# One-hot table look-ups regrouped into two-field units over paired PSUM banks, with the gram clear removed and two late gathers paused

A Trainium2 kernel in raw Bass, reviewed for correctness before it was run.

## The reference

~~~python
import numpy as np
import jax
import jax.numpy as jnp
def _softmax(x, axis=-1):
    return jax.nn.softmax(x, axis=axis)
def _gelu(x):
    return jax.nn.gelu(x, approximate=True)
def _silu(x):
    return jax.nn.silu(x)
def _sigmoid(x):
    return jax.nn.sigmoid(x)
def _layernorm(x, axis=-1, eps=1e-05):
    m = jnp.mean(x, axis=axis, keepdims=True)
    v = jnp.var(x, axis=axis, keepdims=True)
    return (x - m) / jnp.sqrt(v + eps)
def _scatter_add(tgt, idx, src, axis=0):
    return tgt.at[idx].add(src)
def _segment_sum(src, seg, n):
    return jax.ops.segment_sum(src, seg, n)
kernel_name = 'mk_dlrm_tower_d1_rec_r8_6b107f'
def setup_inputs(seed: int=0):
    np.random.seed(seed)
    _w = jnp.asarray
    def _rec_inputs():
        import jax
        import jax.numpy as jnp
        _tk = jax.random.key(seed)
        ids = jnp.stack([jax.random.randint(jax.random.fold_in(_tk, 200 + f), (512,), 0, v, jnp.int32) for f, v in enumerate([125000, 12500, 1000, 12500, 1000, 1250, 1000, 12500, 1250, 1250, 12500, 1250, 1250, 1000, 1000, 1250, 1250, 1000, 1000, 12500, 1250, 12500, 12500, 1000, 1000, 1250])], axis=1)
        tbl_0 = 0.05 * jax.random.normal(jax.random.fold_in(_tk, 500 + 0), (125000, 128), jnp.float32)
        tbl_1 = 0.05 * jax.random.normal(jax.random.fold_in(_tk, 500 + 1), (12500, 128), jnp.float32)
        tbl_2 = 0.05 * jax.random.normal(jax.random.fold_in(_tk, 500 + 2), (1000, 128), jnp.float32)
        tbl_3 = 0.05 * jax.random.normal(jax.random.fold_in(_tk, 500 + 3), (12500, 128), jnp.float32)
        tbl_4 = 0.05 * jax.random.normal(jax.random.fold_in(_tk, 500 + 4), (1000, 128), jnp.float32)
        tbl_5 = 0.05 * jax.random.normal(jax.random.fold_in(_tk, 500 + 5), (1250, 128), jnp.float32)
        tbl_6 = 0.05 * jax.random.normal(jax.random.fold_in(_tk, 500 + 6), (1000, 128), jnp.float32)
        tbl_7 = 0.05 * jax.random.normal(jax.random.fold_in(_tk, 500 + 7), (12500, 128), jnp.float32)
        tbl_8 = 0.05 * jax.random.normal(jax.random.fold_in(_tk, 500 + 8), (1250, 128), jnp.float32)
        tbl_9 = 0.05 * jax.random.normal(jax.random.fold_in(_tk, 500 + 9), (1250, 128), jnp.float32)
        tbl_10 = 0.05 * jax.random.normal(jax.random.fold_in(_tk, 500 + 10), (12500, 128), jnp.float32)
        tbl_11 = 0.05 * jax.random.normal(jax.random.fold_in(_tk, 500 + 11), (1250, 128), jnp.float32)
        tbl_12 = 0.05 * jax.random.normal(jax.random.fold_in(_tk, 500 + 12), (1250, 128), jnp.float32)
        tbl_13 = 0.05 * jax.random.normal(jax.random.fold_in(_tk, 500 + 13), (1000, 128), jnp.float32)
        tbl_14 = 0.05 * jax.random.normal(jax.random.fold_in(_tk, 500 + 14), (1000, 128), jnp.float32)
        tbl_15 = 0.05 * jax.random.normal(jax.random.fold_in(_tk, 500 + 15), (1250, 128), jnp.float32)
        tbl_16 = 0.05 * jax.random.normal(jax.random.fold_in(_tk, 500 + 16), (1250, 128), jnp.float32)
        tbl_17 = 0.05 * jax.random.normal(jax.random.fold_in(_tk, 500 + 17), (1000, 128), jnp.float32)
        tbl_18 = 0.05 * jax.random.normal(jax.random.fold_in(_tk, 500 + 18), (1000, 128), jnp.float32)
        tbl_19 = 0.05 * jax.random.normal(jax.random.fold_in(_tk, 500 + 19), (12500, 128), jnp.float32)
        tbl_20 = 0.05 * jax.random.normal(jax.random.fold_in(_tk, 500 + 20), (1250, 128), jnp.float32)
        tbl_21 = 0.05 * jax.random.normal(jax.random.fold_in(_tk, 500 + 21), (12500, 128), jnp.float32)
        tbl_22 = 0.05 * jax.random.normal(jax.random.fold_in(_tk, 500 + 22), (12500, 128), jnp.float32)
        tbl_23 = 0.05 * jax.random.normal(jax.random.fold_in(_tk, 500 + 23), (1000, 128), jnp.float32)
        tbl_24 = 0.05 * jax.random.normal(jax.random.fold_in(_tk, 500 + 24), (1000, 128), jnp.float32)
        tbl_25 = 0.05 * jax.random.normal(jax.random.fold_in(_tk, 500 + 25), (1250, 128), jnp.float32)
        _rk = jax.random.fold_in(_tk, 7)
        r_dense_features = -0.000520686 + 1.00062 * jax.random.normal(jax.random.fold_in(_rk, 101), (512, 128), jnp.float32)
        W_top1 = 0.0405887 * jax.random.normal(jax.random.fold_in(_tk, 801), (607, 512), jnp.float32)
        W_top2 = 0.0441942 * jax.random.normal(jax.random.fold_in(_tk, 802), (512, 256), jnp.float32)
        W_top3 = 0.0625 * jax.random.normal(jax.random.fold_in(_tk, 803), (256, 1), jnp.float32)
        b_top1 = jnp.zeros((512,), jnp.float32)
        b_top2 = jnp.zeros((256,), jnp.float32)
        return (r_dense_features, ids, tbl_0, tbl_1, tbl_2, tbl_3, tbl_4, tbl_5, tbl_6, tbl_7, tbl_8, tbl_9, tbl_10, tbl_11, tbl_12, tbl_13, tbl_14, tbl_15, tbl_16, tbl_17, tbl_18, tbl_19, tbl_20, tbl_21, tbl_22, tbl_23, tbl_24, tbl_25, W_top1, b_top1, W_top2, b_top2, W_top3)
    r_dense_features, ids, tbl_0, tbl_1, tbl_2, tbl_3, tbl_4, tbl_5, tbl_6, tbl_7, tbl_8, tbl_9, tbl_10, tbl_11, tbl_12, tbl_13, tbl_14, tbl_15, tbl_16, tbl_17, tbl_18, tbl_19, tbl_20, tbl_21, tbl_22, tbl_23, tbl_24, tbl_25, W_top1, b_top1, W_top2, b_top2, W_top3 = _rec_inputs()
    def _L0_rec_setup():
        import jax, jax.numpy as jnp
        import numpy as np
        B, F, D = (2048, 26, 128)
        key = jax.random.key(seed)
        k1, k2 = jax.random.split(key)
        dense_features = jax.random.normal(k1, (B, D), dtype=jnp.float32)
        sparse_values = jax.random.normal(k2, (B, F, D), dtype=jnp.float32)
        return {'dense_features': dense_features, 'sparse_values': sparse_values}
    _L0_rec_all = _L0_rec_setup()
    _L0_rec_in = {k: v for k, v in _L0_rec_all.items() if k in ()}
    del _L0_rec_all
    return {'r_dense_features': r_dense_features, 'ids': ids, 'tbl_0': tbl_0, 'tbl_1': tbl_1, 'tbl_2': tbl_2, 'tbl_3': tbl_3, 'tbl_4': tbl_4, 'tbl_5': tbl_5, 'tbl_6': tbl_6, 'tbl_7': tbl_7, 'tbl_8': tbl_8, 'tbl_9': tbl_9, 'tbl_10': tbl_10, 'tbl_11': tbl_11, 'tbl_12': tbl_12, 'tbl_13': tbl_13, 'tbl_14': tbl_14, 'tbl_15': tbl_15, 'tbl_16': tbl_16, 'tbl_17': tbl_17, 'tbl_18': tbl_18, 'tbl_19': tbl_19, 'tbl_20': tbl_20, 'tbl_21': tbl_21, 'tbl_22': tbl_22, 'tbl_23': tbl_23, 'tbl_24': tbl_24, 'tbl_25': tbl_25, 'W_top1': W_top1, 'b_top1': b_top1, 'W_top2': W_top2, 'b_top2': b_top2, 'W_top3': W_top3}
def reference(r_dense_features, ids, tbl_0, tbl_1, tbl_2, tbl_3, tbl_4, tbl_5, tbl_6, tbl_7, tbl_8, tbl_9, tbl_10, tbl_11, tbl_12, tbl_13, tbl_14, tbl_15, tbl_16, tbl_17, tbl_18, tbl_19, tbl_20, tbl_21, tbl_22, tbl_23, tbl_24, tbl_25, W_top1, b_top1, W_top2, b_top2, W_top3):
    import jax
    import jax.numpy as jnp
    def _L0_rec_ref(dense_features, sparse_values):
        import jax, jax.numpy as jnp
        import numpy as np
        B, F, D = (2048, 26, 128)
        sd = jnp.einsum('bfd,bd->bf', sparse_values, dense_features)
        ss = jnp.einsum('bfd,bgd->bfg', sparse_values, sparse_values)
        iu, ju = jnp.triu_indices(F, k=1)
        pairs = ss[:, iu, ju]
        return jnp.concatenate([dense_features, sd, pairs], axis=1)
    e = jnp.stack([tbl_0[ids[:, 0]], tbl_1[ids[:, 1]], tbl_2[ids[:, 2]], tbl_3[ids[:, 3]], tbl_4[ids[:, 4]], tbl_5[ids[:, 5]], tbl_6[ids[:, 6]], tbl_7[ids[:, 7]], tbl_8[ids[:, 8]], tbl_9[ids[:, 9]], tbl_10[ids[:, 10]], tbl_11[ids[:, 11]], tbl_12[ids[:, 12]], tbl_13[ids[:, 13]], tbl_14[ids[:, 14]], tbl_15[ids[:, 15]], tbl_16[ids[:, 16]], tbl_17[ids[:, 17]], tbl_18[ids[:, 18]], tbl_19[ids[:, 19]], tbl_20[ids[:, 20]], tbl_21[ids[:, 21]], tbl_22[ids[:, 22]], tbl_23[ids[:, 23]], tbl_24[ids[:, 24]], tbl_25[ids[:, 25]]], axis=1)
    z = _L0_rec_ref(r_dense_features, e)
    z = z.reshape(z.shape[0], -1)
    h = jnp.concatenate([z, r_dense_features], axis=1)
    h = jnp.maximum(h @ W_top1 + b_top1, 0.0)
    h = jnp.maximum(h @ W_top2 + b_top2, 0.0)
    y = h @ W_top3
    return y
_drawn_inputs = setup_inputs
def setup_inputs(seed=0):
    import zlib
    import numpy as np
    out = dict(_drawn_inputs(seed))
    spreads = {'b_top1': (0.0, 0.1), 'b_top2': (0.0, 0.1)}
    factors = {}
    for name, (base, spread) in spreads.items():
        noise = np.random.default_rng([zlib.crc32(name.encode()), seed]).standard_normal(out[name].shape)
        drawn = base * np.exp(spread * noise) if base else spread * noise
        out[name] = jnp.asarray(drawn.astype(out[name].dtype))
    for name, factor in factors.items():
        out[name] = (out[name] * factor).astype(out[name].dtype)
    return out
~~~

## The kernel before

This version passed the check below.

~~~python
from contextlib import ExitStack
import numpy as np
import concourse.bass as bass
from concourse import mybir
F32 = mybir.dt.float32
F32R = mybir.dt.float32r
I32 = mybir.dt.int32
I16 = mybir.dt.int16
ALU = mybir.AluOpType
ACT = mybir.ActivationFunctionType
P = 128
BATCH, DIM, FIELDS = 512, 128, 26
TILES = BATCH // P
SLOTS = FIELDS + 1
HALF = (SLOTS - 1) // 2
ETS = SLOTS + 1
H1, H2 = 512, 256
ONEHOT = [2, 4, 6, 13, 14, 17, 18, 23, 24, 5, 8, 9]
CHUNKS = [8, 8, 8, 8, 8, 8, 8, 8, 8, 10, 10, 10]
NOH = len(ONEHOT)
CH_MAX = max(CHUNKS)
ROW_COLS = sum(sorted(set(CHUNKS)))
ROWS_AT = {8: 0, 10: 8}
GATHERED = [f for f in range(FIELDS) if f not in ONEHOT]
FIXED = 1 + NOH
GROUP = [4, 4, 3, 3]
GROUPS = len(GROUP)
GROUP_AT = [sum(GROUP[:i]) for i in range(GROUPS + 1)]
assert GROUP_AT[-1] == len(GATHERED) and SLOTS % 2 == 1
RAWS = 3
TURN_BANKS = 3
PARTS = 8
ACT_CH = [1, 1, 2, 1, 1, 2, 1, 1, 2, 1, 2, 2]
DVE_CH = [n - m for n, m in zip(CHUNKS, ACT_CH)]
NEAR = SLOTS - HALF
ZCH = 3
ZF = SLOTS // ZCH
ZK = ZF * HALF
AHEAD = ZF + HALF
BLK = 32
QUADS = P // BLK
NT1, NT2 = H1 // P, H2 // P
def slot_fields():
    return [0] + [1 + f for f in ONEHOT] + [1 + f for f in GATHERED]
def w1_pair_rows():
    of = slot_fields()
    rows = []
    for f in range(SLOTS):
        for step in range(1, HALF + 1):
            a, b = sorted((of[f], of[(f + step) % SLOTS]))
            if a == 0:
                rows.append(DIM + b - 1)
            else:
                i, j = a - 1, b - 1
                rows.append(DIM + FIELDS + i * FIELDS - i * (i + 1) // 2 + j - i - 1)
    return rows
def dlrm_tower(nc, ids, ids_oh, dense_t, oh_tables, tables, w1_pairs, w1_dense, w2, w3, b1, b2, ident, rows, out):
    ctx = ExitStack()
    with ctx:
        def sb(name, shape, dt=F32):
            return ctx.enter_context(nc.sbuf_tensor(name, shape, dt))
        def psum(name, shape):
            return ctx.enter_context(nc.psum_tensor(name, shape, F32))
        def sem(name):
            return ctx.enter_context(nc.semaphore(name))
        ids_sb = sb("ids_sb", [P, TILES * FIELDS], I32)
        ids_bc = sb("ids_bc", [P, NOH, BATCH], I16)
        ident_sb = sb("ident_sb", [P, P])
        rows_sb = sb("rows_sb", [P, 2 * ROW_COLS + 1])
        raw = sb("raw", [P, RAWS, CH_MAX * DIM])
        hi = sb("hi", [P, 2, CH_MAX * DIM], F32R)
        lo = sb("lo", [P, 2, CH_MAX * DIM], F32R)
        onehot = sb("onehot", [P, 2, CH_MAX, BATCH], F32R)
        dist = sb("dist", [P, BATCH])
        vecs = sb("vecs", [P, BATCH, ETS])
        dense = sb("dense", [P, BATCH])
        got = sb("got", [P, TILES, len(GATHERED), DIM])
        zfull = sb("zfull", [P, SLOTS + HALF, BLK])
        pairs = sb("pairs", [P, SLOTS, HALF])
        zt = sb("zt", [ZK, ZCH, P])
        w1p_sb = sb("w1p_sb", [ZK, ZCH, H1])
        w1d_sb = sb("w1d_sb", [P, 2, H1])
        w2_sb = sb("w2_sb", [P, NT1, H2])
        w3_sb = sb("w3_sb", [P, NT2])
        b1_sb = sb("b1_sb", [P, NT1])
        b2_sb = sb("b2_sb", [P, NT2])
        h1 = sb("h1", [P, NT1, P])
        h2 = sb("h2", [P, NT2, BATCH])
        y_sb = sb("y_sb", [P, TILES])
        turn_ps = [psum(f"turn_ps{i}", [P, 512]) for i in range(TURN_BANKS)]
        gram_ps = psum("gram_ps", [P, BLK, BLK])
        zt_ps = psum("zt_ps", [P, 512])
        h1_ps = [psum(f"h1_ps{i}", [P, 512]) for i in range(2)]
        h1_at = [h1_ps] * (TILES - 1) + [turn_ps[1:3]]
        h2_at = [[banks[m][:, 0:P] for m in range(NT2)] for banks in h1_at]
        y_ps = zt_ps[:, ZCH * P:ZCH * P + TILES]
        zt0_ps = turn_ps[0][0:ZK, 0:P]
        ids_in = sem("ids_in")
        rows_in = sem("rows_in")
        bc_in = [sem(f"bc_in{j}") for j in range(NOH)]
        table_in = [sem(f"table_in{j}") for j in range(NOH)]
        table0_in = sem("table0_in")
        ident_in = sem("ident_in")
        dense_in = sem("dense_in")
        weights_in = sem("weights_in")
        dense_moved = sem("dense_moved")
        gathered = [[sem(f"gathered{t}_{i}") for i in range(GROUPS)] for t in range(TILES)]
        hi_ready = sem("hi_ready")
        lo_ready = sem("lo_ready")
        oh_dve = sem("oh_dve")
        dist_ready = sem("dist_ready")
        oh_act = sem("oh_act")
        looked_up = sem("looked_up")
        fixed_ready = sem("fixed_ready")
        turned = sem("turned")
        vecs_moved = sem("vecs_moved")
        gram_cleared = sem("gram_cleared")
        gram_done = sem("gram_done")
        z_ready = sem("z_ready")
        near_ready = sem("near_ready")
        pairs_ready = sem("pairs_ready")
        zt_done = sem("zt_done")
        zt_ready = sem("zt_ready")
        zt0_ready = sem("zt0_ready")
        w1_summed = sem("w1_summed")
        h1_done = sem("h1_done")
        h1a_ready = sem("h1a_ready")
        h1b_ready = sem("h1b_ready")
        h2_done = sem("h2_done")
        h2_ready = sem("h2_ready")
        h2_far_ready = sem("h2_far_ready")
        y_done = sem("y_done")
        y_ready = sem("y_ready")
        out_done = sem("out_done")
        def walk(f0, f1):
            z = zfull[:]
            return bass.AP(z.tensor, z.offset + BLK + (BLK + 1) * f0, [z.ap[0], [BLK + 1, f1 - f0], [BLK, HALF]])
        def width(j):
            return CHUNKS[j] * DIM
        def row_col(j, c):
            return ROWS_AT[CHUNKS[j]] + c
        block = ctx.enter_context(nc.Block())
        @block.sync
        def _(sp):
            half = width(0) // 2
            sp.dma_start(ids_sb[:], ids).then_inc(ids_in, 16)
            sp.dma_start(raw[:, 0, 0:half], oh_tables[0][:, 0:half]).then_inc(table0_in, 16)
            sp.dma_start(raw[:, 0, half:width(0)], oh_tables[0][:, half:]).then_inc(table_in[0], 16)
            for j in range(1, NOH):
                sp.dma_start(ids_bc[:, j, :], ids_oh[j:j + 1, :].to_broadcast([P, BATCH])).then_inc(bc_in[j], 16)
                if j >= RAWS:
                    sp.wait_ge(lo_ready, j - RAWS + 1)
                sp.dma_start(raw[:, j % RAWS, 0:width(j)], oh_tables[j]).then_inc(table_in[j], 16)
                if j == 1:
                    sp.dma_start(ident_sb[:], ident).then_inc(ident_in, 16)
            sp.dma_start(dense[:], dense_t).then_inc(dense_in, 16)
            for there, here in ((w1p_sb, w1_pairs), (w1d_sb, w1_dense), (w2_sb, w2), (w3_sb, w3), (b1_sb, b1), (b2_sb, b2)):
                sp.dma_start(there[:], here).then_inc(weights_in, 16)
            sp.wait_ge(y_ready, 1)
            sp.dma_start(out, y_sb[:]).then_inc(out_done, 16)
            sp.wait_ge(out_done, 16)
        @block.gpsimd
        def _(pool):
            pool.wait_ge(ids_in, 16)
            for t in range(TILES):
                for i, k in ((i, k) for i in range(GROUPS) for k in range(GROUP_AT[i], GROUP_AT[i + 1])):
                    at = t * FIELDS + GATHERED[k]
                    nc.gpsimd.indirect_dma_start(
                        out=got[:, t, k, :], out_offset=None, in_=tables[k],
                        in_offset=bass.IndirectOffsetOnAxis(ap=ids_sb[:, at:at + 1], axis=0),
                    ).then_inc(gathered[t][i], 16)
        @block.scalar
        def _(act):
            half = width(0) // 2
            act.dma_start(rows_sb[:], rows).then_inc(rows_in, 16)
            act.dma_start(ids_bc[:, 0, :], ids_oh[0:1, :].to_broadcast([P, BATCH])).then_inc(bc_in[0], 16)
            def split(j):
                if j >= 2:
                    act.wait_ge(looked_up, j - 1)
                if j == 0:
                    act.wait_ge(table0_in, 16)
                    nc.scalar.activation(hi[:, 0, 0:half], raw[:, 0, 0:half], ACT.Copy).then_inc(hi_ready, 1)
                    act.wait_ge(table_in[0], 16)
                    nc.scalar.activation(hi[:, 0, half:width(0)], raw[:, 0, half:width(0)], ACT.Copy).then_inc(hi_ready, 1)
                else:
                    act.wait_ge(table_in[j], 16)
                    nc.scalar.activation(hi[:, j % 2, 0:width(j)], raw[:, j % RAWS, 0:width(j)], ACT.Copy).then_inc(hi_ready, 1)
            def mark(j):
                if j == 0:
                    act.wait_ge(rows_in, 16)
                act.wait_ge(bc_in[j], 16)
                for c in range(DVE_CH[j], CHUNKS[j]):
                    n = sum(CHUNKS[i] - DVE_CH[i] for i in range(j)) + c - DVE_CH[j]
                    if n > 0:
                        act.wait_ge(oh_act, n)
                    at = ROW_COLS + row_col(j, c)
                    nc.scalar.activation(dist[:], ids_bc[:, j, :], ACT.Square, bias=rows_sb[:, at:at + 1]
                                         ).then_inc(dist_ready, 1)
                    act.wait_ge(dist_ready, n + 1)
                    nc.scalar.activation(onehot[:, j % 2, c, :], dist[:], ACT.Relu,
                                         bias=rows_sb[:, 2 * ROW_COLS:], scale=-1.0).then_inc(oh_act, 1)
            def move_looked_up(j):
                act.wait_ge(looked_up, j + 1)
                nc.scalar.activation(vecs[:, :, 1 + j], h1_ps[j % 2][:, 0:BATCH], ACT.Copy).then_inc(fixed_ready, 1)
            def move_group(t, i):
                act.wait_ge(turned, GROUPS * t + i + 1)
                nc.scalar.activation(
                    vecs[:, t * P:(t + 1) * P, FIXED + GROUP_AT[i]:FIXED + GROUP_AT[i + 1]],
                    turn_ps[(GROUPS * t + i) % TURN_BANKS][:, 0:GROUP[i] * P].rearrange("d (s b) -> d b s", s=GROUP[i]),
                    ACT.Copy).then_inc(vecs_moved, 1)
            def relu_h1a(t):
                act.wait_ge(h1_done, 2 * t + 1)
                for n in range(NT1 // 2):
                    nc.scalar.activation(h1[:, n, :], h1_at[t][0][:, n * P:(n + 1) * P], ACT.Relu,
                                         bias=b1_sb[:, n:n + 1]).then_inc(h1a_ready, 1)
            def relu_h2(t):
                act.wait_ge(h2_done, NT2 * t + 1)
                nc.scalar.activation(h2[:, 0, t * P:(t + 1) * P], h2_at[t][0], ACT.Relu, bias=b2_sb[:, 0:1]).then_inc(h2_ready, 1)
            def near_pairs(t):
                act.wait_ge(z_ready, 2 * t + 1)
                if t > 0:
                    act.wait_ge(zt_done, t)
                nc.scalar.activation(pairs[:, 0:NEAR, :], walk(0, NEAR), ACT.Copy).then_inc(near_ready, 1)
            split(0)
            mark(0)
            split(1)
            mark(1)
            move_looked_up(0)
            split(2)
            mark(2)
            move_looked_up(1)
            move_group(0, 0)
            split(3)
            mark(3)
            move_looked_up(2)
            split(4)
            mark(4)
            move_looked_up(3)
            move_group(0, 1)
            split(5)
            mark(5)
            move_looked_up(4)
            move_group(0, 2)
            split(6)
            mark(6)
            move_looked_up(5)
            split(7)
            mark(7)
            move_looked_up(6)
            move_group(0, 3)
            split(8)
            mark(8)
            move_looked_up(7)
            move_group(1, 0)
            split(9)
            mark(9)
            move_looked_up(8)
            split(10)
            mark(10)
            move_looked_up(9)
            move_group(1, 1)
            split(11)
            mark(11)
            move_looked_up(10)
            move_group(1, 2)
            move_looked_up(11)
            move_group(1, 3)
            act.wait_ge(weights_in, 6 * 16)
            move_group(2, 0)
            near_pairs(0)
            relu_h1a(0)
            move_group(2, 1)
            near_pairs(1)
            relu_h2(0)
            move_group(2, 2)
            move_group(2, 3)
            relu_h1a(1)
            move_group(3, 0)
            near_pairs(2)
            move_group(3, 1)
            relu_h2(1)
            move_group(3, 2)
            move_group(3, 3)
            relu_h1a(2)
            act.wait_ge(z_ready, 2 * (TILES - 1) + 1)
            act.wait_ge(zt_done, TILES - 1)
            nc.scalar.activation(pairs[:, 0:ZF, :], walk(0, ZF), ACT.Copy).then_inc(near_ready, 1)
            act.wait_ge(z_ready, 2 * (TILES - 1) + 2)
            nc.scalar.activation(pairs[:, ZF:NEAR, :], walk(ZF, NEAR), ACT.Copy).then_inc(near_ready, 1)
            act.wait_ge(zt_done, TILES)
            nc.scalar.activation(zt[:, 0, :], zt0_ps, ACT.Copy).then_inc(zt0_ready, 1)
            relu_h2(2)
            relu_h1a(TILES - 1)
            relu_h2(TILES - 1)
            act.wait_ge(y_done, 1)
            nc.scalar.activation(y_sb[:], y_ps, ACT.Copy).then_inc(y_ready, 1)
        @block.vector
        def _(dve):
            nc.vector.memset(gram_ps[:], 0.0).then_inc(gram_cleared, 1)
            dve.wait_ge(rows_in, 16)
            for j in range(NOH):
                dve.wait_ge(bc_in[j], 16)
                if j >= 2:
                    dve.wait_ge(looked_up, j - 1)
                for c in range(DVE_CH[j]):
                    r = row_col(j, c)
                    nc.vector.tensor_scalar(onehot[:, j % 2, c, :], ids_bc[:, j, :], rows_sb[:, r:r + 1], None,
                                            ALU.is_equal).then_inc(oh_dve, 1)
                    if c == (3 if j > 0 else DVE_CH[0] - 1):
                        dve.wait_ge(hi_ready, j + 2)
                        nc.vector.tensor_tensor(lo[:, j % 2, 0:width(j)], raw[:, j % RAWS, 0:width(j)],
                                                hi[:, j % 2, 0:width(j)], ALU.subtract).then_inc(lo_ready, 1)
            dve.wait_ge(dense_in, 16)
            nc.vector.tensor_copy(vecs[:, :, 0], dense[:]).then_inc(dense_moved, 1)
            dve.wait_ge(weights_in, 6 * 16)
            nc.vector.tensor_tensor(w1d_sb[:, 0, :], w1d_sb[:, 0, :], w1d_sb[:, 1, :], ALU.add).then_inc(w1_summed, 1)
            def pair_products(t):
                dve.wait_ge(gram_done, t + 1)
                if t > 0:
                    dve.wait_ge(near_ready, t)
                    dve.wait_ge(pairs_ready, t)
                nc.vector.transpose(zfull[:, 0:SLOTS, :], gram_ps[:, :, 0:SLOTS].rearrange("q b g -> q g b")
                                    ).then_inc(z_ready, 1)
                nc.vector.transpose(zfull[:, SLOTS:, :], gram_ps[:, :, 0:HALF].rearrange("q b g -> q g b")
                                    ).then_inc(z_ready, 1)
                dve.wait_ge(z_ready, 2 * t + 2)
                if t > 0:
                    dve.wait_ge(zt_done, t)
                nc.vector.tensor_copy(pairs[:, NEAR:, :], walk(NEAR, SLOTS)).then_inc(pairs_ready, 1)
            def zt_copy(t):
                dve.wait_ge(zt_done, t + 1)
                if t > 0:
                    dve.wait_ge(h1_done, 2 * t)
                nc.vector.tensor_copy(zt[:].rearrange("k c b -> k (c b)"), zt_ps[0:ZK, 0:ZCH * P]
                                      ).then_inc(zt_ready, 1)
            def relu_h1b(t):
                dve.wait_ge(h1_done, 2 * t + 2)
                if t > 0:
                    dve.wait_ge(h2_done, NT2 * t)
                for n in range(NT1 // 2, NT1):
                    m = n - NT1 // 2
                    nc.vector.tensor_scalar(h1[:, n, :], h1_at[t][1][:, m * P:(m + 1) * P], b1_sb[:, n:n + 1], 0.0,
                                            ALU.add, ALU.max).then_inc(h1b_ready, 1)
            def relu_h2_far(t):
                dve.wait_ge(h2_done, NT2 * t + 2)
                nc.vector.tensor_scalar(h2[:, 1, t * P:(t + 1) * P], h2_at[t][1], b2_sb[:, 1:2], 0.0, ALU.add, ALU.max
                                        ).then_inc(h2_far_ready, 1)
            pair_products(0)
            zt_copy(0)
            relu_h1b(0)
            pair_products(1)
            relu_h2_far(0)
            zt_copy(1)
            relu_h1b(1)
            pair_products(2)
            relu_h2_far(1)
            zt_copy(2)
            relu_h1b(2)
            dve.wait_ge(gram_done, TILES)
            dve.wait_ge(near_ready, TILES - 1)
            dve.wait_ge(pairs_ready, TILES - 1)
            for row, g0, g1 in ((0, 0, AHEAD), (AHEAD, AHEAD, SLOTS), (SLOTS, 0, HALF)):
                nc.vector.transpose(zfull[:, row:row + g1 - g0, :], gram_ps[:, :, g0:g1].rearrange("q b g -> q g b")
                                    ).then_inc(z_ready, 1)
            dve.wait_ge(z_ready, 2 * (TILES - 1) + 3)
            dve.wait_ge(zt_done, TILES - 1)
            nc.vector.tensor_copy(pairs[:, NEAR:, :], walk(NEAR, SLOTS)).then_inc(pairs_ready, 1)
            dve.wait_ge(zt_done, TILES + 1)
            dve.wait_ge(h1_done, 2 * (TILES - 1))
            nc.vector.tensor_copy(zt[:, 1:, :].rearrange("k c b -> k (c b)"), zt_ps[0:ZK, P:ZCH * P]).then_inc(zt_ready, 1)
            relu_h2_far(2)
            relu_h1b(TILES - 1)
            relu_h2_far(TILES - 1)
        @block.tensor
        def _(pe):
            def look_up(j):
                if j >= 2:
                    pe.wait_ge(fixed_ready, j - 1)
                bank = h1_ps[j % 2]
                for c in range(CHUNKS[j]):
                    if c < DVE_CH[j]:
                        pe.wait_ge(oh_dve, sum(DVE_CH[:j]) + c + 1)
                    else:
                        pe.wait_ge(oh_act, sum(CHUNKS[i] - DVE_CH[i] for i in range(j)) + c - DVE_CH[j] + 1)
                    if c == 0:
                        pe.wait_ge(hi_ready, j + 2 if j > 0 else 1)
                    if j == 0 and c == CHUNKS[0] // 2:
                        pe.wait_ge(hi_ready, 2)
                    nc.tensor.matmul(bank[:, 0:BATCH], hi[:, j % 2, c * DIM:(c + 1) * DIM], onehot[:, j % 2, c, :],
                                     start=(c == 0), stop=False)
                pe.wait_ge(lo_ready, j + 1)
                for c in range(CHUNKS[j]):
                    last = nc.tensor.matmul(bank[:, 0:BATCH], lo[:, j % 2, c * DIM:(c + 1) * DIM], onehot[:, j % 2, c, :],
                                            start=False, stop=(c == CHUNKS[j] - 1))
                last.then_inc(looked_up, 1)
            def turn_group(t, i):
                n = GROUPS * t + i
                pe.wait_ge(gathered[t][i], 16 * GROUP[i])
                if n >= TURN_BANKS:
                    pe.wait_ge(vecs_moved, n + 1 - TURN_BANKS)
                for k in range(GROUP[i]):
                    last = nc.tensor.transpose(turn_ps[n % TURN_BANKS][:, k * P:(k + 1) * P], got[:, t, GROUP_AT[i] + k, :],
                                               ident_sb[:])
                last.then_inc(turned, 1)
            def gram(t, part=0, parts=1):
                if part == 0:
                    pe.wait_ge(vecs_moved, GROUPS * t + GROUPS)
                    if t > 0:
                        pe.wait_ge(z_ready, 2 * t)
                for b in range(BLK * part // parts, BLK * (part + 1) // parts):
                    for j in range(QUADS):
                        v = vecs[:, t * P + BLK * j + b, 0:SLOTS]
                        last = nc.tensor.matmul(gram_ps[BLK * j:BLK * j + SLOTS, b, 0:SLOTS], v, v,
                                                start=True, stop=True)
                if part == parts - 1:
                    last.then_inc(gram_done, 1)
            def turn_pairs(t, c0=0):
                pe.wait_ge(near_ready, t + 1 if c0 == 0 else t + 2)
                for c in range(c0, ZCH):
                    if ZF * (c + 1) > NEAR >= ZF * c:
                        pe.wait_ge(pairs_ready, t + 1)
                    last = nc.tensor.transpose(zt_ps[0:ZK, c * P:(c + 1) * P],
                                               pairs[:, ZF * c:ZF * (c + 1), :].rearrange("b f s -> b (f s)"),
                                               ident_sb[:])
                last.then_inc(zt_done, 1)
            def layer1_dense(t, parts=range(NT1)):
                for n in parts:
                    bank, col = h1_at[t][n // 2], (n % 2) * P
                    nc.tensor.matmul(bank[:, col:col + P], w1d_sb[:, 0, n * P:(n + 1) * P], dense[:, t * P:(t + 1) * P],
                                     start=(n % 2 == 0), stop=False, skip_group_check=True)
            def layer1_pairs(t, parts=range(NT1), c0=0):
                pe.wait_ge(zt_ready, t + 1)
                for n in parts:
                    bank, col = h1_at[t][n // 2], (n % 2) * P
                    for c in range(c0, ZCH):
                        last = nc.tensor.matmul(bank[:, col:col + P], w1p_sb[:, c, n * P:(n + 1) * P], zt[:, c, :],
                                                start=False, stop=(c == ZCH - 1), skip_group_check=True)
                    if n % 2 == 1:
                        last.then_inc(h1_done, 1)
            def layer2(t):
                for m in range(NT2):
                    for n in range(NT1):
                        if m == 0 and n == 0:
                            pe.wait_ge(h1a_ready, NT1 // 2 * (t + 1))
                        if m == 0 and n >= NT1 // 2:
                            pe.wait_ge(h1b_ready, NT1 // 2 * t + n - NT1 // 2 + 1)
                        last = nc.tensor.matmul(h2_at[t][m], w2_sb[:, n, m * P:(m + 1) * P],
                                                h1[:, n, :], start=(n == 0), stop=(n == NT1 - 1))
                    last.then_inc(h2_done, 1)
            def layer3(t):
                for m in range(NT2):
                    pe.wait_ge(h2_far_ready if m else h2_ready, t + 1)
                    last = nc.tensor.matmul(y_ps[:, t:t + 1], h2[:, m, t * P:(t + 1) * P], w3_sb[:, m:m + 1],
                                            start=(m == 0), stop=(m == NT2 - 1))
                if t == TILES - 1:
                    last.then_inc(y_done, 1)
            look_up(0)
            look_up(1)
            pe.wait_ge(ident_in, 16)
            turn_group(0, 0)
            look_up(2)
            look_up(3)
            turn_group(0, 1)
            look_up(4)
            turn_group(0, 2)
            look_up(5)
            look_up(6)
            turn_group(0, 3)
            look_up(7)
            turn_group(1, 0)
            look_up(8)
            look_up(9)
            turn_group(1, 1)
            look_up(10)
            turn_group(1, 2)
            look_up(11)
            turn_group(1, 3)
            pe.wait_ge(gram_cleared, 1)
            pe.wait_ge(fixed_ready, NOH)
            pe.wait_ge(dense_moved, 1)
            gram(0, 0, PARTS)
            pe.wait_ge(weights_in, 6 * 16)
            pe.wait_ge(w1_summed, 1)
            gram(0, 1, PARTS)
            layer1_dense(0, [0])
            gram(0, 2, PARTS)
            gram(0, 3, PARTS)
            layer1_dense(0, [1])
            gram(0, 4, PARTS)
            gram(0, 5, PARTS)
            layer1_dense(0, [2])
            gram(0, 6, PARTS)
            layer1_dense(0, [3])
            gram(0, 7, PARTS)
            turn_group(2, 0)
            gram(1, 0, PARTS)
            gram(1, 1, PARTS)
            turn_pairs(0)
            gram(1, 2, PARTS)
            gram(1, 3, PARTS)
            layer1_pairs(0, [0])
            gram(1, 4, PARTS)
            layer1_pairs(0, [1])
            gram(1, 5, PARTS)
            layer1_pairs(0, [2])
            gram(1, 6, PARTS)
            layer1_pairs(0, [3])
            gram(1, 7, PARTS)
            turn_group(2, 1)
            layer2(0)
            turn_group(2, 2)
            turn_pairs(1)
            turn_group(2, 3)
            gram(2, 0, PARTS)
            gram(2, 1, PARTS)
            pe.wait_ge(h2_ready, 1)
            pe.wait_ge(h2_far_ready, 1)
            layer1_dense(1, [0])
            gram(2, 2, PARTS)
            layer1_dense(1, [1])
            gram(2, 3, PARTS)
            layer1_dense(1, [2])
            gram(2, 4, PARTS)
            layer1_dense(1, [3])
            gram(2, 5, PARTS)
            layer1_pairs(1, [0])
            gram(2, 6, PARTS)
            layer1_pairs(1, [1])
            gram(2, 7, PARTS)
            layer1_pairs(1, [2, 3])
            turn_group(3, 0)
            layer2(1)
            turn_group(3, 1)
            turn_pairs(2)
            pe.wait_ge(h2_ready, 2)
            pe.wait_ge(h2_far_ready, 2)
            layer1_dense(2)
            turn_group(3, 2)
            layer1_pairs(2)
            turn_group(3, 3)
            layer3(0)
            layer3(1)
            gram(3, 0, PARTS)
            gram(3, 1, PARTS)
            layer1_dense(3, [0])
            gram(3, 2, PARTS)
            gram(3, 3, PARTS)
            layer1_dense(3, [1])
            gram(3, 4, PARTS)
            gram(3, 5, PARTS)
            layer1_dense(3, [2])
            gram(3, 6, PARTS)
            layer1_dense(3, [3])
            gram(3, 7, PARTS)
            layer2(2)
            pe.wait_ge(near_ready, TILES)
            nc.tensor.transpose(zt0_ps, pairs[:, 0:ZF, :].rearrange("b f s -> b (f s)"), ident_sb[:]).then_inc(zt_done, 1)
            turn_pairs(TILES - 1, 1)
            pe.wait_ge(zt0_ready, 1)
            for n in range(NT1):
                bank, col = h1_at[TILES - 1][n // 2], (n % 2) * P
                nc.tensor.matmul(bank[:, col:col + P], w1p_sb[:, 0, n * P:(n + 1) * P], zt[:, 0, :],
                                 start=False, stop=False, skip_group_check=True)
            layer1_pairs(TILES - 1, c0=1)
            layer3(2)
            layer2(TILES - 1)
            layer3(TILES - 1)
def kernel(**inputs):
    import concourse.bacc as bacc
    from concourse.bass_utils import run_bass_kernel_spmd
    a = {k: np.asarray(v) for k, v in inputs.items()}
    ids = a["ids"]
    w1 = a["W_top1"]
    row_of = np.concatenate([n * np.arange(P)[:, None] + np.arange(n)[None, :] for n in sorted(set(CHUNKS))], axis=1)
    row_of = row_of.astype(np.float32)
    rows = np.concatenate([row_of, -row_of, np.ones((P, 1), np.float32)], axis=1)
    arrays = {
        "ids": ids.reshape(P, TILES * FIELDS),
        "ids_oh": np.concatenate([ids[:, f].reshape(P, TILES).T.reshape(BATCH) for f in ONEHOT]).reshape(NOH, BATCH).astype(np.int16),
        "dense_t": a["r_dense_features"].reshape(P, TILES, DIM).transpose(2, 1, 0).reshape(DIM, BATCH),
        "w1_pairs": w1[w1_pair_rows()].reshape(ZCH, ZK, H1).transpose(1, 0, 2),
        "w1_dense": np.stack([w1[:DIM], w1[-DIM:]], axis=1),
        "w2": a["W_top2"].reshape(NT1, P, H2).transpose(1, 0, 2),
        "w3": a["W_top3"].reshape(NT2, P).T,
        "b1": a["b_top1"].reshape(NT1, P).T,
        "b2": a["b_top2"].reshape(NT2, P).T,
        "ident": np.eye(P, dtype=np.float32),
        "rows": rows,
    }
    for f, n in zip(ONEHOT, CHUNKS):
        table = a[f"tbl_{f}"]
        arrays[f"oh_{f}"] = np.concatenate([table, np.zeros((n * P - len(table), DIM), np.float32)]).reshape(P, n * DIM)
    for f in GATHERED:
        arrays[f"tbl_{f}"] = a[f"tbl_{f}"]
    arrays = {k: np.ascontiguousarray(v) for k, v in arrays.items()}
    nc = bacc.Bacc("TRN2", target_bir_lowering=False, num_devices=1)
    d = {k: nc.dram_tensor(k, v.shape, mybir.dt.from_np(v.dtype), kind="ExternalInput").ap()
         for k, v in arrays.items()}
    y = nc.dram_tensor("y", (BATCH, 1), F32, kind="ExternalOutput").ap()
    dlrm_tower(nc, d["ids"], d["ids_oh"], d["dense_t"], [d[f"oh_{f}"] for f in ONEHOT],
               [d[f"tbl_{f}"] for f in GATHERED], d["w1_pairs"], d["w1_dense"], d["w2"], d["w3"],
               d["b1"], d["b2"], d["ident"], d["rows"], y.rearrange("(p t) o -> p (t o)", t=TILES))
    r = run_bass_kernel_spmd(nc, [arrays], core_ids=[0])
    return r.results[0]["y"]
~~~

## The change

The twelve small tables are now looked up in pairs of fields. Each pair is cut into two units of row chunks, so that one comparison marks the same chunk for both fields across 1024 columns and one ScalarE copy moves both finished vectors. Pairs alternate between the two gram banks and the two layer-1 banks, which gives each pair two whole banks and leaves finite data in the gram banks without a separate clear. Row numbering becomes one scheme for all tables, and GpSimd holds back two late gathers until earlier gram work is done.

~~~diff
--- before.py
+++ after.py
@@ -18,21 +18,35 @@
 ONEHOT = [2, 4, 6, 13, 14, 17, 18, 23, 24, 5, 8, 9]
 CHUNKS = [8, 8, 8, 8, 8, 8, 8, 8, 8, 10, 10, 10]
 NOH = len(ONEHOT)
 CH_MAX = max(CHUNKS)
-ROW_COLS = sum(sorted(set(CHUNKS)))
-ROWS_AT = {8: 0, 10: 8}
+ROW_COLS = CH_MAX
 GATHERED = [f for f in range(FIELDS) if f not in ONEHOT]
 FIXED = 1 + NOH
 GROUP = [4, 4, 3, 3]
 GROUPS = len(GROUP)
 GROUP_AT = [sum(GROUP[:i]) for i in range(GROUPS + 1)]
 assert GROUP_AT[-1] == len(GATHERED) and SLOTS % 2 == 1
 RAWS = 3
+PAIRS = NOH // 2
+def unit_columns(u):
+    n = CHUNKS[u // 2 * 2:u // 2 * 2 + 2]
+    half = min(n) // 2
+    cs = range(half) if u % 2 == 0 else range(half, max(n))
+    return [(c, s) for c in cs for s in range(2) if c < n[s]]
+UNITS = 2 * PAIRS
+COLS = [unit_columns(u) for u in range(UNITS)]
+COLS_MAX = max(len(q) for q in COLS)
+MARKS = [[(c, [x for x, _ in q].index(c), [s for x, s in q if x == c][0], [x for x, _ in q].count(c))
+          for c in sorted({x for x, _ in q})] for q in COLS]
 TURN_BANKS = 3
+PAUSES = (34, 36)
 PARTS = 8
-ACT_CH = [1, 1, 2, 1, 1, 2, 1, 1, 2, 1, 2, 2]
-DVE_CH = [n - m for n, m in zip(CHUNKS, ACT_CH)]
+ACT_MARKS = [0, 1, 0, 1, 1, 0, 1, 1, 1, 1, 1, 1]
+ACT_AT = [2, 3, 3, 3, 3, 3, 3, 3, 3, 3, 4, 4]
+def by_act(u, m):
+    return ACT_AT[u] <= m < ACT_AT[u] + ACT_MARKS[u]
+DVE_MARKS = [len(MARKS[u]) - ACT_MARKS[u] for u in range(UNITS)]
 NEAR = SLOTS - HALF
 ZCH = 3
 ZF = SLOTS // ZCH
 ZK = ZF * HALF
@@ -63,16 +77,16 @@
             return ctx.enter_context(nc.psum_tensor(name, shape, F32))
         def sem(name):
             return ctx.enter_context(nc.semaphore(name))
         ids_sb = sb("ids_sb", [P, TILES * FIELDS], I32)
-        ids_bc = sb("ids_bc", [P, NOH, BATCH], I16)
+        ids_bc = sb("ids_bc", [P, PAIRS, 2 * BATCH], I16)
         ident_sb = sb("ident_sb", [P, P])
         rows_sb = sb("rows_sb", [P, 2 * ROW_COLS + 1])
-        raw = sb("raw", [P, RAWS, CH_MAX * DIM])
-        hi = sb("hi", [P, 2, CH_MAX * DIM], F32R)
-        lo = sb("lo", [P, 2, CH_MAX * DIM], F32R)
-        onehot = sb("onehot", [P, 2, CH_MAX, BATCH], F32R)
-        dist = sb("dist", [P, BATCH])
+        raw = sb("raw", [P, RAWS, COLS_MAX * DIM])
+        hi = sb("hi", [P, 2, COLS_MAX * DIM], F32R)
+        lo = sb("lo", [P, 2, COLS_MAX * DIM], F32R)
+        onehot = sb("onehot", [P, 2, COLS_MAX * BATCH], F32R)
+        dist = sb("dist", [P, 2 * BATCH])
         vecs = sb("vecs", [P, BATCH, ETS])
         dense = sb("dense", [P, BATCH])
         got = sb("got", [P, TILES, len(GATHERED), DIM])
         zfull = sb("zfull", [P, SLOTS + HALF, BLK])
@@ -87,19 +101,22 @@
         h1 = sb("h1", [P, NT1, P])
         h2 = sb("h2", [P, NT2, BATCH])
         y_sb = sb("y_sb", [P, TILES])
         turn_ps = [psum(f"turn_ps{i}", [P, 512]) for i in range(TURN_BANKS)]
-        gram_ps = psum("gram_ps", [P, BLK, BLK])
+        gram_banks = psum("gram_ps", [P, 2, 512])
+        gram_ps = gram_banks[:].rearrange("p s (b g) -> p (s b) g", g=BLK)
         zt_ps = psum("zt_ps", [P, 512])
-        h1_ps = [psum(f"h1_ps{i}", [P, 512]) for i in range(2)]
+        h1_banks = psum("h1_ps", [P, 2, 512])
+        h1_ps = [h1_banks[:, i, :] for i in range(2)]
+        pair_banks = [gram_banks, h1_banks]
         h1_at = [h1_ps] * (TILES - 1) + [turn_ps[1:3]]
         h2_at = [[banks[m][:, 0:P] for m in range(NT2)] for banks in h1_at]
         y_ps = zt_ps[:, ZCH * P:ZCH * P + TILES]
         zt0_ps = turn_ps[0][0:ZK, 0:P]
         ids_in = sem("ids_in")
         rows_in = sem("rows_in")
-        bc_in = [sem(f"bc_in{j}") for j in range(NOH)]
-        table_in = [sem(f"table_in{j}") for j in range(NOH)]
+        bc_in = [sem(f"bc_in{k}") for k in range(PAIRS)]
+        table_in = [sem(f"table_in{u}") for u in range(UNITS)]
         table0_in = sem("table0_in")
         ident_in = sem("ident_in")
         dense_in = sem("dense_in")
         weights_in = sem("weights_in")
@@ -113,9 +130,8 @@
         looked_up = sem("looked_up")
         fixed_ready = sem("fixed_ready")
         turned = sem("turned")
         vecs_moved = sem("vecs_moved")
-        gram_cleared = sem("gram_cleared")
         gram_done = sem("gram_done")
         z_ready = sem("z_ready")
         near_ready = sem("near_ready")
         pairs_ready = sem("pairs_ready")
@@ -134,26 +150,35 @@
         out_done = sem("out_done")
         def walk(f0, f1):
             z = zfull[:]
             return bass.AP(z.tensor, z.offset + BLK + (BLK + 1) * f0, [z.ap[0], [BLK + 1, f1 - f0], [BLK, HALF]])
-        def width(j):
-            return CHUNKS[j] * DIM
-        def row_col(j, c):
-            return ROWS_AT[CHUNKS[j]] + c
+        def width(u):
+            return len(COLS[u]) * DIM
+        def dve_marks(u, m):
+            return sum(DVE_MARKS[:u]) + sum(not by_act(u, i) for i in range(m))
+        def act_marks(u, m):
+            return sum(ACT_MARKS[:u]) + sum(by_act(u, i) for i in range(m))
+        def mark_of(u, q):
+            return [c for c, _, _, _ in MARKS[u]].index(COLS[u][q][0])
+        def columns(u, m):
+            c, q, s, n = MARKS[u][m]
+            return onehot[:, u % 2, q * BATCH:(q + n) * BATCH], ids_bc[:, u // 2, s * BATCH:(s + n) * BATCH]
         block = ctx.enter_context(nc.Block())
         @block.sync
         def _(sp):
             half = width(0) // 2
             sp.dma_start(ids_sb[:], ids).then_inc(ids_in, 16)
             sp.dma_start(raw[:, 0, 0:half], oh_tables[0][:, 0:half]).then_inc(table0_in, 16)
             sp.dma_start(raw[:, 0, half:width(0)], oh_tables[0][:, half:]).then_inc(table_in[0], 16)
-            for j in range(1, NOH):
-                sp.dma_start(ids_bc[:, j, :], ids_oh[j:j + 1, :].to_broadcast([P, BATCH])).then_inc(bc_in[j], 16)
-                if j >= RAWS:
-                    sp.wait_ge(lo_ready, j - RAWS + 1)
-                sp.dma_start(raw[:, j % RAWS, 0:width(j)], oh_tables[j]).then_inc(table_in[j], 16)
-                if j == 1:
+            for u in range(1, UNITS):
+                if u >= RAWS:
+                    sp.wait_ge(lo_ready, u - RAWS + 1)
+                sp.dma_start(raw[:, u % RAWS, 0:width(u)], oh_tables[u]).then_inc(table_in[u], 16)
+                if u == 1:
                     sp.dma_start(ident_sb[:], ident).then_inc(ident_in, 16)
+                if u % 2 == 1 and u < UNITS - 1:
+                    k = u // 2 + 1
+                    sp.dma_start(ids_bc[:, k, :], ids_oh[k:k + 1, :].to_broadcast([P, 2 * BATCH])).then_inc(bc_in[k], 16)
             sp.dma_start(dense[:], dense_t).then_inc(dense_in, 16)
             for there, here in ((w1p_sb, w1_pairs), (w1d_sb, w1_dense), (w2_sb, w2), (w3_sb, w3), (b1_sb, b1), (b2_sb, b2)):
                 sp.dma_start(there[:], here).then_inc(weights_in, 16)
             sp.wait_ge(y_ready, 1)
@@ -164,45 +189,49 @@
             pool.wait_ge(ids_in, 16)
             for t in range(TILES):
                 for i, k in ((i, k) for i in range(GROUPS) for k in range(GROUP_AT[i], GROUP_AT[i + 1])):
                     at = t * FIELDS + GATHERED[k]
+                    if t * len(GATHERED) + k in PAUSES:
+                        pool.wait_ge(gram_done, PAUSES.index(t * len(GATHERED) + k) + 1)
                     nc.gpsimd.indirect_dma_start(
                         out=got[:, t, k, :], out_offset=None, in_=tables[k],
                         in_offset=bass.IndirectOffsetOnAxis(ap=ids_sb[:, at:at + 1], axis=0),
                     ).then_inc(gathered[t][i], 16)
         @block.scalar
         def _(act):
             half = width(0) // 2
+            act.dma_start(ids_bc[:, 0, :], ids_oh[0:1, :].to_broadcast([P, 2 * BATCH])).then_inc(bc_in[0], 16)
             act.dma_start(rows_sb[:], rows).then_inc(rows_in, 16)
-            act.dma_start(ids_bc[:, 0, :], ids_oh[0:1, :].to_broadcast([P, BATCH])).then_inc(bc_in[0], 16)
-            def split(j):
-                if j >= 2:
-                    act.wait_ge(looked_up, j - 1)
-                if j == 0:
+            def split(u):
+                if u >= 2:
+                    act.wait_ge(looked_up, u - 1)
+                if u == 0:
                     act.wait_ge(table0_in, 16)
                     nc.scalar.activation(hi[:, 0, 0:half], raw[:, 0, 0:half], ACT.Copy).then_inc(hi_ready, 1)
                     act.wait_ge(table_in[0], 16)
                     nc.scalar.activation(hi[:, 0, half:width(0)], raw[:, 0, half:width(0)], ACT.Copy).then_inc(hi_ready, 1)
                 else:
-                    act.wait_ge(table_in[j], 16)
-                    nc.scalar.activation(hi[:, j % 2, 0:width(j)], raw[:, j % RAWS, 0:width(j)], ACT.Copy).then_inc(hi_ready, 1)
-            def mark(j):
-                if j == 0:
-                    act.wait_ge(rows_in, 16)
-                act.wait_ge(bc_in[j], 16)
-                for c in range(DVE_CH[j], CHUNKS[j]):
-                    n = sum(CHUNKS[i] - DVE_CH[i] for i in range(j)) + c - DVE_CH[j]
+                    act.wait_ge(table_in[u], 16)
+                    nc.scalar.activation(hi[:, u % 2, 0:width(u)], raw[:, u % RAWS, 0:width(u)], ACT.Copy).then_inc(hi_ready, 1)
+            def mark(u):
+                act.wait_ge(rows_in, 16)
+                act.wait_ge(bc_in[u // 2], 16)
+                for m in range(ACT_AT[u], ACT_AT[u] + ACT_MARKS[u]):
+                    c, _, _, fields = MARKS[u][m]
+                    there, row_numbers = columns(u, m)
+                    far = dist[:, 0:fields * BATCH]
+                    n = act_marks(u, m)
                     if n > 0:
                         act.wait_ge(oh_act, n)
-                    at = ROW_COLS + row_col(j, c)
-                    nc.scalar.activation(dist[:], ids_bc[:, j, :], ACT.Square, bias=rows_sb[:, at:at + 1]
+                    nc.scalar.activation(far, row_numbers, ACT.Square, bias=rows_sb[:, ROW_COLS + c:ROW_COLS + c + 1]
                                          ).then_inc(dist_ready, 1)
                     act.wait_ge(dist_ready, n + 1)
-                    nc.scalar.activation(onehot[:, j % 2, c, :], dist[:], ACT.Relu,
-                                         bias=rows_sb[:, 2 * ROW_COLS:], scale=-1.0).then_inc(oh_act, 1)
-            def move_looked_up(j):
-                act.wait_ge(looked_up, j + 1)
-                nc.scalar.activation(vecs[:, :, 1 + j], h1_ps[j % 2][:, 0:BATCH], ACT.Copy).then_inc(fixed_ready, 1)
+                    nc.scalar.activation(there, far, ACT.Relu, bias=rows_sb[:, 2 * ROW_COLS:], scale=-1.0
+                                         ).then_inc(oh_act, 1)
+            def move_looked_up(k):
+                act.wait_ge(looked_up, 2 * k + 2)
+                nc.scalar.activation(vecs[:, :, 1 + 2 * k:3 + 2 * k], pair_banks[k % 2][:].rearrange("d s b -> d b s"),
+                                     ACT.Copy).then_inc(fixed_ready, 1)
             def move_group(t, i):
                 act.wait_ge(turned, GROUPS * t + i + 1)
                 nc.scalar.activation(
                     vecs[:, t * P:(t + 1) * P, FIXED + GROUP_AT[i]:FIXED + GROUP_AT[i + 1]],
@@ -224,47 +253,41 @@
             split(0)
             mark(0)
             split(1)
             mark(1)
-            move_looked_up(0)
             split(2)
             mark(2)
-            move_looked_up(1)
+            move_looked_up(0)
             move_group(0, 0)
             split(3)
             mark(3)
-            move_looked_up(2)
             split(4)
             mark(4)
-            move_looked_up(3)
+            move_looked_up(1)
             move_group(0, 1)
             split(5)
             mark(5)
-            move_looked_up(4)
             move_group(0, 2)
             split(6)
             mark(6)
-            move_looked_up(5)
+            move_looked_up(2)
+            move_group(0, 3)
             split(7)
             mark(7)
-            move_looked_up(6)
-            move_group(0, 3)
             split(8)
             mark(8)
-            move_looked_up(7)
+            move_looked_up(3)
             move_group(1, 0)
             split(9)
             mark(9)
-            move_looked_up(8)
+            move_group(1, 1)
             split(10)
             mark(10)
-            move_looked_up(9)
-            move_group(1, 1)
+            move_looked_up(4)
+            move_group(1, 2)
             split(11)
             mark(11)
-            move_looked_up(10)
-            move_group(1, 2)
-            move_looked_up(11)
+            move_looked_up(5)
             move_group(1, 3)
             act.wait_ge(weights_in, 6 * 16)
             move_group(2, 0)
             near_pairs(0)
@@ -295,22 +318,22 @@
             act.wait_ge(y_done, 1)
             nc.scalar.activation(y_sb[:], y_ps, ACT.Copy).then_inc(y_ready, 1)
         @block.vector
         def _(dve):
-            nc.vector.memset(gram_ps[:], 0.0).then_inc(gram_cleared, 1)
             dve.wait_ge(rows_in, 16)
-            for j in range(NOH):
-                dve.wait_ge(bc_in[j], 16)
-                if j >= 2:
-                    dve.wait_ge(looked_up, j - 1)
-                for c in range(DVE_CH[j]):
-                    r = row_col(j, c)
-                    nc.vector.tensor_scalar(onehot[:, j % 2, c, :], ids_bc[:, j, :], rows_sb[:, r:r + 1], None,
-                                            ALU.is_equal).then_inc(oh_dve, 1)
-                    if c == (3 if j > 0 else DVE_CH[0] - 1):
-                        dve.wait_ge(hi_ready, j + 2)
-                        nc.vector.tensor_tensor(lo[:, j % 2, 0:width(j)], raw[:, j % RAWS, 0:width(j)],
-                                                hi[:, j % 2, 0:width(j)], ALU.subtract).then_inc(lo_ready, 1)
+            for u in range(UNITS):
+                if u % 2 == 0:
+                    dve.wait_ge(bc_in[u // 2], 16)
+                if u >= 2:
+                    dve.wait_ge(looked_up, u - 1)
+                for m, (c, _, _, _) in enumerate(MARKS[u]):
+                    if by_act(u, m):
+                        continue
+                    there, row_numbers = columns(u, m)
+                    nc.vector.tensor_scalar(there, row_numbers, rows_sb[:, c:c + 1], None, ALU.is_equal).then_inc(oh_dve, 1)
+                dve.wait_ge(hi_ready, u + 2)
+                nc.vector.tensor_tensor(lo[:, u % 2, 0:width(u)], raw[:, u % RAWS, 0:width(u)],
+                                        hi[:, u % 2, 0:width(u)], ALU.subtract).then_inc(lo_ready, 1)
             dve.wait_ge(dense_in, 16)
             nc.vector.tensor_copy(vecs[:, :, 0], dense[:]).then_inc(dense_moved, 1)
             dve.wait_ge(weights_in, 6 * 16)
             nc.vector.tensor_tensor(w1d_sb[:, 0, :], w1d_sb[:, 0, :], w1d_sb[:, 1, :], ALU.add).then_inc(w1_summed, 1)
@@ -372,27 +395,29 @@
             relu_h1b(TILES - 1)
             relu_h2_far(TILES - 1)
         @block.tensor
         def _(pe):
-            def look_up(j):
-                if j >= 2:
-                    pe.wait_ge(fixed_ready, j - 1)
-                bank = h1_ps[j % 2]
-                for c in range(CHUNKS[j]):
-                    if c < DVE_CH[j]:
-                        pe.wait_ge(oh_dve, sum(DVE_CH[:j]) + c + 1)
+            def look_up(u):
+                banks = pair_banks[u // 2 % 2]
+                if u >= 4 and u % 2 == 0:
+                    pe.wait_ge(fixed_ready, u // 2 - 1)
+                for q, (c, s) in enumerate(COLS[u]):
+                    m = mark_of(u, q)
+                    if by_act(u, m):
+                        pe.wait_ge(oh_act, act_marks(u, m) + 1)
                     else:
-                        pe.wait_ge(oh_act, sum(CHUNKS[i] - DVE_CH[i] for i in range(j)) + c - DVE_CH[j] + 1)
-                    if c == 0:
-                        pe.wait_ge(hi_ready, j + 2 if j > 0 else 1)
-                    if j == 0 and c == CHUNKS[0] // 2:
+                        pe.wait_ge(oh_dve, dve_marks(u, m) + 1)
+                    if q == 0:
+                        pe.wait_ge(hi_ready, u + 2 if u > 0 else 1)
+                    if u == 0 and q == len(COLS[0]) // 2:
                         pe.wait_ge(hi_ready, 2)
-                    nc.tensor.matmul(bank[:, 0:BATCH], hi[:, j % 2, c * DIM:(c + 1) * DIM], onehot[:, j % 2, c, :],
-                                     start=(c == 0), stop=False)
-                pe.wait_ge(lo_ready, j + 1)
-                for c in range(CHUNKS[j]):
-                    last = nc.tensor.matmul(bank[:, 0:BATCH], lo[:, j % 2, c * DIM:(c + 1) * DIM], onehot[:, j % 2, c, :],
-                                            start=False, stop=(c == CHUNKS[j] - 1))
+                    nc.tensor.matmul(banks[:, s, :], hi[:, u % 2, q * DIM:(q + 1) * DIM],
+                                     onehot[:, u % 2, q * BATCH:(q + 1) * BATCH], start=(c == 0), stop=False)
+                pe.wait_ge(lo_ready, u + 1)
+                for q, (c, s) in enumerate(COLS[u]):
+                    last = nc.tensor.matmul(banks[:, s, :], lo[:, u % 2, q * DIM:(q + 1) * DIM],
+                                            onehot[:, u % 2, q * BATCH:(q + 1) * BATCH], start=False,
+                                            stop=(c == CHUNKS[u // 2 * 2 + s] - 1))
                 last.then_inc(looked_up, 1)
             def turn_group(t, i):
                 n = GROUPS * t + i
                 pe.wait_ge(gathered[t][i], 16 * GROUP[i])
@@ -463,21 +488,20 @@
             turn_group(0, 1)
             look_up(4)
             turn_group(0, 2)
             look_up(5)
+            turn_group(0, 3)
             look_up(6)
-            turn_group(0, 3)
             look_up(7)
             turn_group(1, 0)
             look_up(8)
+            turn_group(1, 1)
             look_up(9)
-            turn_group(1, 1)
+            turn_group(1, 2)
             look_up(10)
-            turn_group(1, 2)
             look_up(11)
             turn_group(1, 3)
-            pe.wait_ge(gram_cleared, 1)
-            pe.wait_ge(fixed_ready, NOH)
+            pe.wait_ge(fixed_ready, PAIRS)
             pe.wait_ge(dense_moved, 1)
             gram(0, 0, PARTS)
             pe.wait_ge(weights_in, 6 * 16)
             pe.wait_ge(w1_summed, 1)
@@ -570,14 +594,13 @@
     from concourse.bass_utils import run_bass_kernel_spmd
     a = {k: np.asarray(v) for k, v in inputs.items()}
     ids = a["ids"]
     w1 = a["W_top1"]
-    row_of = np.concatenate([n * np.arange(P)[:, None] + np.arange(n)[None, :] for n in sorted(set(CHUNKS))], axis=1)
-    row_of = row_of.astype(np.float32)
+    row_of = (np.arange(P)[:, None] + P * np.arange(CH_MAX)[None, :]).astype(np.float32)
     rows = np.concatenate([row_of, -row_of, np.ones((P, 1), np.float32)], axis=1)
     arrays = {
         "ids": ids.reshape(P, TILES * FIELDS),
-        "ids_oh": np.concatenate([ids[:, f].reshape(P, TILES).T.reshape(BATCH) for f in ONEHOT]).reshape(NOH, BATCH).astype(np.int16),
+        "ids_oh": np.concatenate([ids[:, f].reshape(P, TILES).T.reshape(BATCH) for f in ONEHOT]).reshape(PAIRS, 2 * BATCH).astype(np.int16),
         "dense_t": a["r_dense_features"].reshape(P, TILES, DIM).transpose(2, 1, 0).reshape(DIM, BATCH),
         "w1_pairs": w1[w1_pair_rows()].reshape(ZCH, ZK, H1).transpose(1, 0, 2),
         "w1_dense": np.stack([w1[:DIM], w1[-DIM:]], axis=1),
         "w2": a["W_top2"].reshape(NT1, P, H2).transpose(1, 0, 2),
@@ -586,19 +609,20 @@
         "b2": a["b_top2"].reshape(NT2, P).T,
         "ident": np.eye(P, dtype=np.float32),
         "rows": rows,
     }
-    for f, n in zip(ONEHOT, CHUNKS):
-        table = a[f"tbl_{f}"]
-        arrays[f"oh_{f}"] = np.concatenate([table, np.zeros((n * P - len(table), DIM), np.float32)]).reshape(P, n * DIM)
+    padded = [np.concatenate([a[f"tbl_{f}"], np.zeros((n * P - len(a[f"tbl_{f}"]), DIM), np.float32)])
+              for f, n in zip(ONEHOT, CHUNKS)]
+    for u in range(UNITS):
+        arrays[f"oh_{u}"] = np.concatenate([padded[u // 2 * 2 + s][c * P:(c + 1) * P] for c, s in COLS[u]], axis=1)
     for f in GATHERED:
         arrays[f"tbl_{f}"] = a[f"tbl_{f}"]
     arrays = {k: np.ascontiguousarray(v) for k, v in arrays.items()}
     nc = bacc.Bacc("TRN2", target_bir_lowering=False, num_devices=1)
     d = {k: nc.dram_tensor(k, v.shape, mybir.dt.from_np(v.dtype), kind="ExternalInput").ap()
          for k, v in arrays.items()}
     y = nc.dram_tensor("y", (BATCH, 1), F32, kind="ExternalOutput").ap()
-    dlrm_tower(nc, d["ids"], d["ids_oh"], d["dense_t"], [d[f"oh_{f}"] for f in ONEHOT],
+    dlrm_tower(nc, d["ids"], d["ids_oh"], d["dense_t"], [d[f"oh_{u}"] for u in range(UNITS)],
                [d[f"tbl_{f}"] for f in GATHERED], d["w1_pairs"], d["w1_dense"], d["w2"], d["w3"],
                d["b1"], d["b2"], d["ident"], d["rows"], y.rearrange("(p t) o -> p (t o)", t=TILES))
     r = run_bass_kernel_spmd(nc, [arrays], core_ids=[0])
     return r.results[0]["y"]
~~~

## The check

The check is the build for the chip, then a run in the instruction-level simulator with its race detector on. The run must end, and the outputs must be finite and agree with the reference within bounds. The ways it can end:

A. it passes
B. a data race: two accesses to the same memory (SBUF, PSUM or DRAM) that nothing orders, a PSUM bank conflict among them
C. a semaphore race: a wait that different increments can meet, or an increment or clear that is not ordered with a wait and can change what the wait sees
D. deadlock or hang: instructions wait on each other for ever, whether the build finds the cycle, the simulator stops, or the run times out
E. NaN or inf turns up in an output or on the way
F. wrong values: finite, but they differ from the reference by more than the check allows
G. a read of memory that was never written or still holds another tile's data, or an access out of bounds
H. the build refuses the kernel: no space, an operand or instruction that the hardware rules do not allow, or a check of the builder such as low-precision accumulation
I. the chip stops the program with an error

## The review, before the run

**Unit geometry.** Units 0 to 8 have 8 columns and 4 marks. Unit 9 (chunk counts 8 and 10) has 10 columns and 6 marks; its chunks 8 and 9 belong to field s=1 only. Units 10 and 11 have 10 columns and 5 marks. `columns` gives unit 9's chunk 8 the one-hot slot 8 and ids 512:1024, which is right. `row_of` is `p + 128*c`, and the host stacks `padded[...][c*P:(c+1)*P]`, so the two agree. `rows` has 10+10+1 = 21 columns; `ROW_COLS + c` and `2 * ROW_COLS` index it correctly.

**PSUM accumulation.** `start=(c == 0)` fires once per bank, in the even unit. Odd units only add. `stop` falls on the last `lo` matmul of each bank, c=7 and c=9 for pair 4. The two open groups lie in different banks, and the transposes that run between units use `turn_ps`.

**Bank reuse.** Pair k uses `pair_banks[k % 2]`. Before unit 4, 6, 8 and 10, PE waits for `fixed_ready` 1, 2, 3 and 4, meaning pair k-2 has been moved. `move_looked_up(k)` waits for `looked_up` 2k+2, the end of the odd unit. `pe.wait_ge(fixed_ready, PAIRS)` guards both the first gram write and the first layer-1 write.

**Removed memset.** The transposes read partitions 27 to 31 of each quadrant, which gram matmuls never write. Pairs 0, 2 and 4 wrote all 128 partitions by 512 columns of both gram banks, so those bytes are finite. They land in the last five places of `zfull`'s 32-wide rows. `walk` reads element `(f+step)*32 + f` with f at most 26, so they are never used. PE wrote them before `gram_done`, so the read is ordered.

**SBUF reuse.**
- `raw`: SP waits for `lo_ready` u-2, so the unit three back has been both copied and subtracted.
- `hi`, `lo`, `onehot`: ACT and DVE wait for `looked_up` u-1 before refilling a half. That completion also implies the earlier `lo` subtraction.
- `dist`: `oh_act` n guards the overwrite and `dist_ready` n+1 guards the read.
- `ids_bc`: each pair has its own slot and semaphore. SP issues k = 1..5 at u = 1, 3, 5, 7, 9, before units 2, 4, 6, 8, 10 need them.

**Counts.** `hi_ready` reaches u+2 after unit u, because unit 0 increments twice. `dve_marks` and `act_marks` follow each engine's issue order and skip exactly what `by_act` skips.

**Deadlock.** ACT's order was walked against PE's. `move_group(0,2)` follows `split(5)` and needs `look_up(4)`, whose inputs are ready. `move_group(0,3)` needs the transpose after `look_up(5)`. `move_group(1,1)` needs the one after `look_up(8)`, and `move_group(1,2)` the one after `look_up(9)`. Each needs only units already split and marked. The `vecs_moved` waits (1 to 5) are met earlier in ACT's order.

**Pauses.** Gather 34 is tile 2, k=6, in group 1, and waits for `gram_done` 1. Gather 36 is k=8, the first of group 2, and waits for 2. PE finishes gram(0) before any tile-2 transpose. It finishes gram(1) after `turn_group(2,0)`, whose k=0..3 are not paused, and before `turn_group(2,1)`. There is no cycle.

**Space.** PSUM is 3+2+1+2 = 8 banks. SBUF sums to about 210,850 bytes per partition, against 212,992 if 208 KiB is usable, as the Trainium skill's "SBUF — State Buffer" page says. Doubling `dist` costs 2048 bytes. This margin of about 2 KB deserves the least trust, since alignment and constants also take some.

**Operands.** The `gram_ps` rearrange merges strides 512×2 and 32×16 into 32×32, the earlier layout. `move_looked_up` reads two banks in one ScalarE instruction, which the skill's "Advanced Engine Details and Errata" page allows on TRN2.

**Numerics.** Squared distances stay below 2^24 (1279² is about 1.64 million). The hi/lo split is unchanged.

Chances: A 0.88, B 0.03, C 0.01, D 0.02, E 0.01, F 0.01, G 0.01, H 0.03, I 0.00.

Forecast: A

## The result

The version passed the check. It also gave the right result on a Trainium2 chip.

## Why

The check passed and the chip gave the right result. Each risky place below, space apart, is closed by lines of code.

**Two banks, two units, one sum each.** Every pair accumulates field s in `banks[:, s, :]`. The start flag is `start=(c == 0)`, and chunk 0 appears only in the even unit, once for each s. The odd unit's chunks and all `lo` matmuls therefore add to the same bank. The flag tests the chunk number and not the position in the unit. With `start=(q == 0)`, bank 1 would never get a start. The odd unit would also restart bank 0, and about half of that field's look-ups would be lost (not run).

**Bank reuse.** Pair k takes `pair_banks[k % 2]`, and `pe.wait_ge(fixed_ready, u // 2 - 1)` makes units 4, 6, 8 and 10 wait for counts 1 to 4. Each of those counts means that the pair two back was copied out. `move_looked_up(k)` itself waits for `looked_up` 2k+2, the end of the odd unit. `fixed_ready` now rises six times instead of twelve, and the wait before gram was lowered to match: `pe.wait_ge(fixed_ready, PAIRS)`. Left at `NOH`, that wait would ask for 12 when only 6 arrive, and PE would stop (not run).

**The removed memset.** The transposes read all 32 partitions of each quadrant, while gram matmuls write only 27. Before, the memset supplied the other five. Now pairs 0, 2 and 4 write 128 partitions by 512 columns in both gram banks, so those bytes are written and finite. After the transpose they sit at places 27 to 31 of each `zfull` row. `walk` reads element 32·(f+step)+f with f at most 26, so no product uses them. Without those look-ups in the gram banks, the transposes would have read memory that was never written (not run).

**Row numbering.** `row_of` is now p + 128·c, and the host cuts tables by `padded[u // 2 * 2 + s][c * P:(c + 1) * P]`, which is the same mapping. Changing one without the other would select wrong rows. Unit 9 is the irregular one: 6 marks for 10 columns. Its chunks 8 and 9 belong to field 1 only, and `MARKS` records that start field and a count of 1.

**Half-buffers.** `hi`, `lo` and `onehot` are refilled only after `looked_up` reaches u-1, which means unit u-2 is finished. SP refills `raw` only after `lo_ready` reaches u-2. That subtraction came after the ScalarE copy through `hi_ready`, so both readers are done.

**Pauses.** Gather 34 is tile 2, k=6; gather 36 is tile 2, k=8. In PE's order `turn_group(2, 0)` comes first, then `gram(1, 7, PARTS)`, then `turn_group(2, 1)` and `turn_group(2, 2)`. Only gathers k=0 to 3 feed `turn_group(2, 0)`, and these come before both pauses in GpSimd's order. A pause for `gram_done` 2 on one of those four would hold PE at `turn_group(2, 0)`, ahead of the very gram it waits for (not run).

**Space.** The tensors sum to 210,848 bytes per partition, 1,984 more than before, and the build accepted them.

The evidence does not settle whether the change is faster, what the pauses gain, or how much SBUF really remains.

## On a chip

A simulator pass leaves open real engine and DMA timing. The Trainium skill's "PSUM — Partial Sum Buffer" page says that two engines meeting in one bank and quadrant raise an error and can spoil data. Here the run on a Trainium2 chip gave the right result, which answers this for that run but does not cover every timing.

## The review in hindsight

The forecast was right. The deciding step was the one on the removed memset: "Pairs 0, 2 and 4 wrote all 128 partitions by 512 columns of both gram banks, so those bytes are finite." It went on to show through `walk` that the stale places are never used, so both the unwritten-read and the wrong-value suspicion were closed. The walk of ScalarE's order against PE's, and the placing of gathers 34 and 36 in their groups, closed the deadlock cases. The SBUF sum was the place trusted least; the build accepted it, and the sum agrees with the declared shapes. No real flaw stands out.

## What to carry to other kernels

When a clear is removed, list the bytes that only the clear wrote, find which earlier instruction now writes them, and check that no result depends on their values. When work is regrouped, recount every semaphore whose unit of counting changed, and test start flags against the irregular group as well as the regular ones. For a new wait on a producer engine, find the consumer in code order and check that it does not stand ahead of the instruction that meets the wait.
